# A change to a kernel

A Trainium2 kernel in raw Bass. Each change is traced through the code before it is run; then its result is given, and at the end why.

## The inputs

From the reference program:

~~~python
kernel_name = 'mk_xattn_ffn_d1_seqx_r8_817af8'
~~~

The reference program's inputs, by name, type and shape:

~~~text
x: float32 [8, 256, 128]
ctx_1024: float32 [8, 256, 128]
L0_xattn_Wi_w: float32 [8, 384]
L0_xattn_Wi_b: float32 [8]
L0_xattn_Wf_w: float32 [8, 384]
L0_xattn_Wf_b: float32 [8]
L0_xattn_gn_w: float32 [128]
L0_xattn_gn_b: float32 [128]
L0_ffn_router_w: float32 [128, 8]
L0_ffn_w1: float32 [8, 128, 128]
L0_ffn_w2: float32 [8, 128, 128]
L0_ffn_shared_gate_up: float32 [128, 256]
L0_ffn_shared_down: float32 [128, 128]
L0_ffn_shared_gate_w: float32 [128, 1]
~~~

## The kernel

This version passes the check below. Parts that the changes do not touch are left out, as marked.

~~~python
import numpy as np
from contextlib import ExitStack
import concourse.bass as bass
from concourse import mybir
B, S, D = 8, 256, 128
H, HD = 8, 16
E = 8
P = 128
C = 64
NT = B * S // P
TPB = S // P
NC = S // C
VW = HD + 1
HW = H * VW
GRP = 4
NG = NT // GRP
FIRST = (0, 2)
COUNT = (2, 6)
ROW0 = (0, 64)
BH = ROW0[1] + COUNT[1] * H
SLOTS = BH // H
LOGS = 8
EARLY = 4
QB = 4
W1P = 5
EPS = 1e-5
NEG = -1e30
NP = 3
KG = H * NP
KM = KG + NP
KE = KM + C
KR = 96
NF = B // 2
NS = E + 1
NH = E + 2
WIDE = 2 * S
K_ID = 0
K_IOTA = K_ID + P
K_ONE = K_IOTA + E
K_HALF = K_ONE + 1
K_MASK = K_HALF + TPB * H
K_COLS = K_MASK + HW
def xattn_moe(nc, x_d, ctx_d, wi_d, wf_d, bi_d, bf_d, gnw_d, gnb_d, router_d, gate_d, w1_d, w2_d, gu_d,
# ... lines 44 to 46 left out
    ALU, ACT, AX = mybir.AluOpType, mybir.ActivationFunctionType, mybir.AxisListType
    ctx = ExitStack()
    with ctx:
        def sb(name, shape, dt=f32):
            return ctx.enter_context(nc.sbuf_tensor(name, shape, dt))
        def sem(name):
            return ctx.enter_context(nc.semaphore(name))
# ... lines 54 to 95 left out
        T_EM, T_WQ, T_WK = 0, 2, 4
# ... lines 97 to 102 left out
        mr = sb("mr", [P, 2, H, S], bf16)
        qblk = sb("qblk", [P, QB, 2, H, S], f16)
        dd = sb("dd", [P, 2, TPB, H, C])
        ct = sb("ct", [P, 2, TPB, H, C])
# ... lines 107 to 139 left out
        comb = sb("comb", [P, 2, GRP, NS])
        hh = sb("hh", [P, NS, WIDE])
        ob = xs
        ident = const[:, K_ID:K_ID + P]
        iota = const[:, K_IOTA:K_IOTA + E]
        mask = const[:, K_MASK:K_MASK + HW]
        one = const[:, K_ONE:K_ONE + 1]
        neghalf = const[:, K_HALF:K_HALF + TPB * H]
        bank = [ctx.enter_context(nc.psum_tensor(f"bank{i}", [P, 512], f32)) for i in range(8)]
        pS, pP, pC, pX = bank[0], bank[1], bank[2], bank[3]
        pO, pH = bank[4:6], bank[6:8]
        pD = (pS, pP)
        def pairs_bank(b, t):
            return pH[t] if b < EARLY else pD[t]
        def scores_bank(b, t):
            return pO[0] if b < EARLY and t else pS
        QBANK = (pH[0], pO[0], pH[0], pO[0])
        CBANK = (pH[1], pO[1], pH[1], pO[1])
        ROWS = (pP, pO[0])
        FACT = (pC, pO[1])
        consts_in, gatew_in, bias_in, gn_in, ffn_in = sem("consts_in"), sem("gatew_in"), sem("bias_in"), \
            sem("gn_in"), sem("ffn_in")
        x_in = [sem(f"x_in{g}") for g in range(NG)]
        ctx_in = [sem(f"ctx_in{g}") for g in range(NG)]
        m_in, q_in = sem("m_in"), [sem(f"q_in{i}") for i in range(B // 2)]
        outer_in, w1_in, out_done = sem("outer_in"), sem("w1_in"), sem("out_done")
        g_in = [sem(f"g_in{b}") for b in range(B)]
        zeros_set, zeros_late, ones_set = sem("zeros_set"), sem("zeros_late"), sem("ones_set")
        stats1_ready, var1_ready, rstd1_ready = sem("stats1_ready"), sem("var1_ready"), sem("rstd1_ready")
        shift1_ready = [sem(f"shift1_ready{g}") for g in range(NG)]
        q_ready = [sem(f"q_ready{g}") for g in range(NG)]
        qT_done, kT_done, qT_hi, kT_hi, qT_lo, kT_lo = (sem(n) for n in (
            "qT_done", "kT_done", "qT_hi", "kT_hi", "qT_lo", "kT_lo"))
        qT_copied = sem("qT_copied")
        wgT_done, wgT_copied, wg_split = sem("wgT_done"), sem("wgT_copied"), sem("wg_split")
        gates_done, gtok_ready, gateT_done = sem("gates_done"), sem("gtok_ready"), sem("gateT_done")
        abs_ready, exp_ready, ln_ready, forget_ready = sem("abs_ready"), sem("exp_ready"), sem("ln_ready"), \
            sem("forget_ready")
        csum_ready, gg_ready, m_ready, negR_ready, md_ready = sem("csum_ready"), sem("gg_ready"), sem("m_ready"), \
            sem("negR_ready"), sem("md_ready")
        fac_ready, em_ready = sem("fac_ready"), sem("em_ready")
        gplanes_ready, mplanes_ready, pairs_done = sem("gplanes_ready"), sem("mplanes_ready"), sem("pairs_done")
        tokT_done, tok_ready = sem("tokT_done"), sem("tok_ready")
        w1_hi, w1_lo, wr_split = sem("w1_hi"), sem("w1_lo"), sem("wr_split")
        dve_chain, pool_chain = sem("dve_chain"), sem("pool_chain")
        cen_ready, vcen_done, vx_ready, kw_ready, decay_ready = sem("cen_ready"), sem("vcen_done"), sem("vx_ready"), sem("kw_ready"), \
            sem("decay_ready")
        scores_done, ct_ready = sem("scores_done"), sem("ct_ready")
        state_done, cst_ready, intra_done, inter_done = sem("state_done"), sem("cst_ready"), sem("intra_done"), \
            sem("inter_done")
# ... lines 190 to 207 left out
        def rows_of(hf):
            return slice(ROW0[hf], ROW0[hf] + COUNT[hf] * H)
        def batches_of(hf):
            return slice(FIRST[hf], FIRST[hf] + COUNT[hf])
        def slots_of(hf):
            return slice(ROW0[hf] // H, ROW0[hf] // H + COUNT[hf])
        def part(b):
            return 1 if b >= FIRST[1] else 0
        def batch_rows(b):
            a = ROW0[part(b)] + (b - FIRST[part(b)]) * H
            return slice(a, a + H)
        def wait_root(eng, b):
            if b < LOGS:
                eng.wait_ge(root_ready, b + 1)
            else:
                eng.wait_ge(rstd_ready, b - LOGS + 1)
        def tiles_of(g):
            return slice(g * GRP, (g + 1) * GRP)
        def tokens_of(g):
            return slice(g * GRP * P, (g + 1) * GRP * P)
        @block.sync
        def _(sp):
            def load_x(g):
                sp.dma_start(xs[:, tiles_of(g), :], x_v[:, tiles_of(g), :]).then_inc(x_in[g], 16)
            def load_ctx(g):
                sp.dma_start(cx[:, tiles_of(g), :], c_v[:, tiles_of(g), :]).then_inc(ctx_in[g], 16)
            def q_planes(i, part):
                if i % 2:
                    sp.wait_ge(zeros_late, QB - 1)
                else:
                    sp.wait_ge(zeros_set, 1)
                    sp.wait_ge(zeros_late, 1)
                sp.wait_ge(qT_hi, i + 1)
                sp.wait_ge(qT_lo, i + 1)
                if i >= 2:
                    sp.wait_ge(scores_done, TPB * (2 * i - 2))
                k = 2 * i % QB
                for h in range(part * H // 2, (part + 1) * H // 2):
                    r = slice(h * HD, (h + 1) * HD)
                    sp.dma_start(qblk[r, k:k + 2, :, h, :],
                                 qT2[r, 2 * i:2 * i + 2])\
                        .then_inc(q_in[i], 16)
            def m_plane(i, p):
                sp.wait_ge(mplanes_ready, NP * part(2 * i) + p + 1)
                r = slice(batch_rows(2 * i).start, batch_rows(2 * i + 1).stop)
                sp.dma_start(mr[KG + p:KG + p + 1, 0:2], pm[r, p]).then_inc(m_in, 16)
            def g_rows(b):
                sp.wait_ge(outer_in, 48)
                sp.wait_ge(gplanes_ready, part(b) + 1)
                sp.dma_start(gl[0:KG, b * S:(b + 1) * S],
                             pg[batch_rows(b)].rearrange("h p s -> h (p s)")).then_inc(g_in[b], 16)
            def m_rows(i):
                sp.wait_ge(outer_in, 48)
                if i:
                    sp.wait_ge(pairs_done, TPB * 2 * i)
                m_plane(i, 0)
                m_plane(i, 1)
            def m_row(i):
                m_plane(i, 2)
            def load_outer():
                sp.dma_start(gl[0:KR, :].bitcast(u16), gl_d).then_inc(outer_in, 16)
                for k in range(2):
                    sp.dma_start(mr[0:KR, k].rearrange("k h s -> k (h s)").bitcast(u16), mr_d).then_inc(outer_in, 16)
            def load_norm():
                sp.dma_start(gnw[:, :], gnw_d).then_inc(gn_in, 16)
                sp.dma_start(gnb[:, :], gnb_d).then_inc(gn_in, 16)
            def load_up():
                sp.dma_start(w1[:, 0:E, :], w1_d.rearrange("e d f -> d e f")).then_inc(w1_in, 16)
                sp.dma_start(w1[:, E:E + 2, :], gu_d.rearrange("d (g f) -> d g f", g=2)).then_inc(w1_in, 16)
            def load_down():
                sp.dma_start(wr[:, 0:E], router_d).then_inc(ffn_in, 16)
                sp.dma_start(wr[:, E:E + 1], gate_d).then_inc(ffn_in, 16)
                sp.dma_start(w2[:, 0:E, :], w2_d.rearrange("e f d -> f e d")).then_inc(ffn_in, 16)
                sp.dma_start(w2[:, E, :], down_d).then_inc(ffn_in, 16)
            def store(f):
                if f == NF - 1:
                    sp.wait_ge(acc_half, 1)
                    sp.dma_start(o_v[:, f * GRP:f * GRP + TPB, :], ob[:, f * GRP:f * GRP + TPB]).then_inc(out_done, 16)
                else:
                    sp.wait_ge(acc_ready, NS * (f + 1))
                    sp.dma_start(o_v[:, tiles_of(f), :], ob[:, tiles_of(f)]).then_inc(out_done, 16)
            load_x(0)
            load_ctx(0)
            load_x(1)
            load_ctx(1)
            load_x(2)
            load_ctx(2)
            load_x(3)
            load_ctx(3)
            sp.dma_start(bi[:, :], bi_d).then_inc(bias_in, 16)
            sp.dma_start(bf[:, :], bf_d).then_inc(bias_in, 16)
            load_outer()
            load_norm()
            q_planes(0, 0)
            q_planes(0, 1)
            load_down()
            load_up()
            g_rows(0)
            m_rows(0)
            g_rows(1)
            m_row(0)
            q_planes(1, 0)
            q_planes(1, 1)
            m_rows(1)
            m_row(1)
            g_rows(2)
            g_rows(3)
            g_rows(4)
            g_rows(5)
            g_rows(6)
            g_rows(7)
            q_planes(2, 0)
            q_planes(2, 1)
            m_rows(2)
            m_row(2)
            q_planes(3, 0)
            q_planes(3, 1)
            m_rows(3)
            m_row(3)
            store(0)
            store(1)
# ... lines 329 to 332 left out
        def _(pool):
            G = nc.gpsimd
            chain = [0]
            def link(ins):
                chain[0] += 1
                ins.then_inc(pool_chain, 1)
                pool.wait_ge(pool_chain, chain[0])
            def root(g):
                s = tiles_of(g)
                pool.wait_ge(consts_in, 16)
                pool.wait_ge(var1_ready, g + 1)
                G.tensor_tensor(rs1[:, s], ve1[:, s], neghalf[:, 0:GRP], ALU.pow).then_inc(rstd1_ready, 1)
            def shift(g):
                s = tiles_of(g)
                pool.wait_ge(rstd1_ready, g + 1)
                G.tensor_tensor(sh1[:, s], nm1[:, s], rs1[:, s], ALU.mult).then_inc(shift1_ready[g], 1)
            def g_planes(hf):
                r = rows_of(hf)
                link(G.memset(settled[:, :], 0.0))
                pool.wait_ge(gg_ready, hf + 1)
                link(G.tensor_copy(pg[r, 0], gg[r, :]))
                link(G.tensor_tensor(gres[r, :], gg[r, :], pg[r, 0], ALU.subtract))
                link(G.tensor_copy(pg[r, 1], gres[r, :]))
                G.tensor_tensor(pg[r, 2], gres[r, :], pg[r, 1], ALU.subtract).then_inc(gplanes_ready, 1)
                pool.wait_ge(gplanes_ready, hf + 1)
            def weighted_values(b):
                k = b % 2
                pool.wait_ge(vx_ready, b * TPB // GRP + 1)
                pool.wait_ge(tok_ready, part(b) + 1)
                if b >= 2:
                    pool.wait_ge(state_done, b - 1)
                for v in range(4):
                    a = b * TPB + (1 if v == 3 else 0)
                    G.tensor_tensor(
                        kw[:, k, v, :, 0:HD], vx[:, a, :, 0:HD],
                        tok[:, T_WK + v, b, :].rearrange("p (h o) -> p h o", o=1).to_broadcast([P, H, HD]),
                        ALU.mult)
                G.tensor_copy(kw[:, k, :, :, HD], tok[:, T_WK:T_WK + 4, b, :]).then_inc(kw_ready, 1)
            def residual_bias(b):
                pool.wait_ge(gn_in, 32)
                pool.wait_ge(x_in[b * TPB // GRP], 16)
                for t in range(b * TPB, (b + 1) * TPB):
                    ins = G.tensor_tensor(xg[:, t], xs[:, t], gnb[:, :], ALU.add)
                ins.then_inc(xg_ready, 1)
            def times_weight(b):
                k = b % 2
                pool.wait_ge(gn_in, 32)
                pool.wait_ge(y_ready, b + 1)
                if b >= 2:
                    pool.wait_ge(x2_ready, b - 1)
                G.tensor_tensor(yw[:, k].rearrange("p t (h d) -> p t h d", h=H), y[:, k, :, :, 0:HD],
                                gnw[:, :].rearrange("p (o h d) -> p o h d", o=1, h=H)
                                .to_broadcast([P, TPB, H, HD]), ALU.mult).then_inc(yw_ready, 1)
            def head_root(b):
                pool.wait_ge(ve_ready, b + 1)
                if b >= 2:
                    pool.wait_ge(x2_ready, b - 1)
                G.tensor_tensor(rstd[:, b % 2], ve[:, b % 2], neghalf, ALU.pow).then_inc(rstd_ready, 1)
            def residual(b):
# ... lines 392 to 395 left out
                link(G.tensor_tensor(yh, yh, rstd[:, k].rearrange("p (m o) -> p m o", o=1)
                                     .to_broadcast([P, TPB * H, HD]), ALU.mult))
                pool.wait_ge(xg_ready, b + 1)
                s = slice(b * TPB, (b + 1) * TPB)
                G.tensor_tensor(x2[:, s], yw[:, k], xg[:, s], ALU.add).then_inc(x2_ready, 1)
            def token_root(b):
                s = slice(b * TPB, (b + 1) * TPB)
                pool.wait_ge(ve2_ready, b + 1)
                G.tensor_tensor(rs2[:, s], ve2[:, s], neghalf[:, 0:TPB], ALU.pow).then_inc(rstd2_ready, 1)
            def token_shift(b):
                s = slice(b * TPB, (b + 1) * TPB)
                pool.wait_ge(rstd2_ready, b + 1)
                G.tensor_tensor(sh2[:, s], nm2[:, s], rs2[:, s], ALU.mult).then_inc(shift2_ready, 1)
            def w1_low(i):
                n = NH // W1P
                pool.wait_ge(w1_hi, 1)
                G.tensor_tensor(w12[:, 1, i * n:(i + 1) * n], w1[:, i * n:(i + 1) * n],
                                w12[:, 0, i * n:(i + 1) * n], ALU.subtract).then_inc(w1_lo, 1)
            def clear_planes(k):
                G.memset(qblk[:, k].rearrange("p a h s -> p (a h s)").bitcast(f32), 0.0).then_inc(zeros_late, 1)
            G.memset(vx[:, :, :, HD:VW], 1.0).then_inc(ones_set, 1)
            G.memset(wk[:, :, :], 0.0).then_inc(ones_set, 1)
            G.memset(wq[:, 0:C], 0.0).then_inc(ones_set, 1)
            G.memset(ti[0:C, 0, :, :], 0.0).then_inc(ones_set, 1)
            G.memset(gtok[:, :, :, COUNT[0]:ROW0[1] // H], 0.0).then_inc(ones_set, 1)
            clear_planes(1)
            root(0)
            shift(0)
            root(1)
            root(2)
            shift(2)
            clear_planes(2)
            clear_planes(3)
            root(3)
            g_planes(0)
            weighted_values(0)
            weighted_values(1)
            g_planes(1)
            residual_bias(0)
            w1_low(0)
            weighted_values(2)
            weighted_values(3)
            times_weight(0)
            residual_bias(1)
            w1_low(1)
            w1_low(2)
            w1_low(3)
            w1_low(4)
            residual(0)
            weighted_values(4)
# ... lines 446 to 472 left out
            times_weight(5)
            residual(5)
            times_weight(6)
            token_root(5)
            token_shift(5)
            times_weight(7)
            residual(6)
            residual(7)
            token_root(6)
            token_shift(6)
            token_root(7)
            token_shift(7)
        @block.scalar
        def _(act):
            A = nc.scalar
            def exp_table():
                A.preload_act_table_set("natural_log_exp_and_others")
            def silu_table():
                A.preload_act_table_set("silu_and_others")
            def normalise(g):
                act.wait_ge(shift1_ready[g], 1)
                for t in range(g * GRP, (g + 1) * GRP):
                    ins = A.activation(q[:, t], xs[:, t], ACT.Identity, bias=sh1[:, t:t + 1],
                                       scale=rs1[:, t:t + 1])
                ins.then_inc(q_ready[g], 1)
            def ctx_high(g):
                act.wait_ge(kT_done, g + 1)
                A.copy(kT2[:, 0, tokens_of(g)], CBANK[g][:, :]).then_inc(kT_hi, 1)
            def centred(g):
                act.wait_ge(vcen_done, g + 1)
                A.copy(vx[:, tiles_of(g), :, 0:HD].rearrange("p t h d -> p (t h) d"),
                       CBANK[g][:, :].rearrange("p (m d) -> p m d", d=HD)).then_inc(vx_ready, 1)
            def q_high(g):
                act.wait_ge(qT_done, g + 1)
                A.copy(qT2[:, 2 * g:2 * g + 2, 0, :],
                       QBANK[g][:, :].rearrange("p (b s) -> p b s", b=2)).then_inc(qT_hi, 1)
            def q_copy(g):
                act.wait_ge(qT_lo, g + 1)
                A.copy(qT[:, tokens_of(g)], QBANK[g][:, :]).then_inc(qT_copied, 1)
            def magnitude(hf):
                r = rows_of(hf)
                act.wait_ge(bias_in, 32)
                act.wait_ge(gateT_done, hf + 1)
                A.activation(absf[r, :], ROWS[hf][r, S:2 * S], ACT.Abs, bias=bf[r, :]).then_inc(abs_ready, 1)
            def softplus(hf):
                r = rows_of(hf)
                act.wait_ge(abs_ready, hf + 1)
                A.activation(ef[r, :], absf[r, :], ACT.Exp, scale=-1.0).then_inc(exp_ready, 1)
                act.wait_ge(exp_ready, hf + 1)
                A.activation(lf[r, :], ef[r, :], ACT.Ln, bias=one[r, :]).then_inc(ln_ready, 1)
            def factors(hf):
                r = rows_of(hf)
                act.wait_ge(ones_set, 4)
                act.wait_ge(negR_ready, hf + 1)
                for n in range(NC - 1):
                    A.activation(wk[r, n, 0:(n + 1) * C], gg[r, 0:(n + 1) * C], ACT.Exp,
                                 bias=negR[r, n:n + 1])
                    ins = A.activation(wq[r, (n + 1) * C:(n + 2) * C], mm[r, (n + 1) * C:(n + 2) * C],
                                       ACT.Exp, bias=mm[r, (n + 1) * C - 1:(n + 1) * C], scale=-1.0)
                ins.then_inc(fac_ready, 1)
            def floor_factor(hf):
                r = rows_of(hf)
                act.wait_ge(md_ready, hf + 1)
                A.activation(em[r, :], md[r, :], ACT.Exp, scale=-1.0).then_inc(em_ready, 1)
            def decay(b, t):
                act.wait_ge(pairs_done, TPB * b + t + 1)
                if b >= 2:
                    act.wait_ge(ct_ready, TPB * (b - 2) + t + 1)
                A.activation(dd[:, b % 2, t].rearrange("p h i -> p (h i)"), pairs_bank(b, t)[:, :], ACT.Exp)\
                    .then_inc(decay_ready, 1)
            def square(b):
                act.wait_ge(y_ready, b + 1)
                if b >= 2:
                    act.wait_ge(ve_ready, b - 1)
                A.activation(sq[:, b % 2], y[:, b % 2, :, :, 0:HD].rearrange("p t h d -> p (t h) d"),
                             ACT.Square).then_inc(sq_ready, 1)
            def head_log(b):
                act.wait_ge(ve_ready, b + 1)
                if b >= 2:
                    act.wait_ge(rough_ready, b - 1)
                A.activation(lnv[:, b % 2], ve[:, b % 2], ACT.Ln).then_inc(log_ready, 1)
            def head_exp(b):
                act.wait_ge(log_ready, b + 1)
                if b >= 2:
                    act.wait_ge(root_ready, b - 1)
                A.activation(rough[:, b % 2], lnv[:, b % 2], ACT.Exp, scale=-0.5).then_inc(rough_ready, 1)
            def normalise_again(b):
                act.wait_ge(shift2_ready, b + 1)
                for t in range(b * TPB, (b + 1) * TPB):
                    ins = A.activation(xn[:, t], x2[:, t], ACT.Identity, bias=sh2[:, t:t + 1],
                                       scale=rs2[:, t:t + 1])
                ins.then_inc(xn_ready, 1)
            def w1_high():
                act.wait_ge(w1_in, 32)
                A.copy(w12[:, 0], w1[:, :, :]).then_inc(w1_hi, 1)
            def xn_high(f):
                act.wait_ge(xnT_done, f + 1)
                if f >= 2:
                    act.wait_ge(hid_done, NH * (f - 1))
                A.copy(xnT2[:, f % 2, 0], pX[:, :]).then_inc(xnT_hi, 1)
            def router_exp(f):
                act.wait_ge(lm_ready, f + 1)
                A.activation(ex[:, :], lm[:, :], ACT.Exp).then_inc(ex_ready, 1)
            def silu(f, e):
                act.wait_ge(hid_done, NH * f + e + 1)
                if f >= 1:
                    act.wait_ge(down_done, NS * (f - 1) + e + 1)
                A.activation(hh[:, e], pH[e % 2][:, :], ACT.Silu).then_inc(silu_ready, 1)
            act.dma_start(const[:, :], const_d).then_inc(consts_in, 16)
            act.dma_start(wg[0:H, :], wi_d).then_inc(gatew_in, 16)
            act.dma_start(wg[H:2 * H, :], wf_d).then_inc(gatew_in, 16)
            exp_table()
            ctx_high(0)
            normalise(0)
            ctx_high(1)
            centred(0)
            q_high(0)
            ctx_high(2)
            q_copy(0)
            centred(1)
            normalise(2)
            q_high(1)
            ctx_high(3)
            magnitude(0)
            q_copy(1)
            softplus(0)
            q_high(2)
            centred(2)
            centred(3)
            q_high(3)
            q_copy(2)
            factors(0)
            q_copy(3)
            floor_factor(0)
            magnitude(1)
            softplus(1)
            decay(0, 0)
            decay(0, 1)
            factors(1)
            decay(1, 0)
            decay(1, 1)
            floor_factor(1)
            w1_high()
            square(0)
            decay(2, 0)
            head_log(0)
            decay(2, 1)
            head_exp(0)
            square(1)
            decay(3, 0)
            decay(3, 1)
            head_log(1)
            head_exp(1)
# ... lines 626 to 630 left out
            square(3)
            decay(4, 0)
            decay(4, 1)
            head_log(3)
            decay(5, 0)
            head_exp(3)
            xn_high(0)
            decay(5, 1)
            normalise_again(2)
            router_exp(0)
            decay(6, 0)
            silu_table()
            silu(0, 0)
            square(4)
            silu(0, 1)
            exp_table()
            decay(6, 1)
            normalise_again(3)
            decay(7, 0)
            head_log(4)
            decay(7, 1)
            xn_high(1)
            head_exp(4)
# ... lines 654 to 719 left out
        def _(pe):
            PAIR = ((0, 0), (1, 0), (0, 1))
            scored, paired, paired_late, summing = [0], [-1], [-1], [0]
            def turn_weights():
                pe.wait_ge(gatew_in, 32)
                for i in range(3):
                    ins = pe.transpose(pC[:, i * 16:(i + 1) * 16], wg[:, i * D:(i + 1) * D],
                                       ident[0:2 * H, 0:2 * H])
                ins.then_inc(wgT_done, 1)
            def turn_ctx(g):
                pe.wait_ge(ctx_in[g], 16)
                if g >= 2:
                    pe.wait_ge(vx_ready, g - 1)
                for t in range(GRP):
                    ins = pe.transpose(CBANK[g][:, t * P:(t + 1) * P], cx[:, g * GRP + t], ident)
                ins.then_inc(kT_done, 1)
            def centre(g):
                pe.wait_ge(cen_ready, 1)
                pe.wait_ge(kT_lo, g + 1)
                for t in range(GRP):
                    for u in range(2):
                        ins = pe.matmul(CBANK[g][:, t * P:(t + 1) * P],
                                        kT2[:, u, (g * GRP + t) * P:(g * GRP + t + 1) * P], cen[:, :],
                                        start=(u == 0), stop=(u == 1))
                ins.then_inc(vcen_done, 1)
            def turn_q(g):
                pe.wait_ge(q_ready[g], 1)
                if g >= 2:
                    pe.wait_ge(qT_copied, g - 1)
                for t in range(GRP):
                    ins = pe.transpose(QBANK[g][:, t * P:(t + 1) * P], q[:, g * GRP + t, :], ident)
                ins.then_inc(qT_done, 1)
            def gates(hf, g):
                pe.wait_ge(wg_split, 1)
                pe.wait_ge(qT_lo, g + 1)
                pe.wait_ge(kT_lo, g + 1)
                if hf:
                    pe.wait_ge(gtok_ready, 1)
                for t in range(g * GRP, (g + 1) * GRP):
                    c = (t - FIRST[hf] * TPB) * 2 * H
                    s = slice(t * P, (t + 1) * P)
                    h = slice(t % TPB * P, (t % TPB + 1) * P)
                    for j in range(2):
                        for i, (u, v) in enumerate(PAIR):
                            src = kT2[:, u, s] if j else qT2[:, t // TPB, u, h]
                            ins = pe.matmul(pX[:, c:c + 2 * H], src, wg2[:, v, j],
                                            start=(i + j == 0), stop=(i == 2 and j == 1))
                ins.then_inc(gates_done, 1)
            def turn_gates(hf):
                pe.wait_ge(gtok_ready, hf + 1)
                if hf:
                    pe.wait_ge(ones_set, 5)
                    pe.wait_ge(qT_copied, NG)
                for i in range(2):
                    for t in range(TPB):
                        ins = pe.transpose(ROWS[hf][0:rows_of(hf).stop, (i * TPB + t) * P:(i * TPB + t + 1) * P],
                                           gtok[:, i, t, 0:slots_of(hf).stop].rearrange("p b h -> p (b h)"),
                                           ident)
                ins.then_inc(gateT_done, 1)
            def turn_factors(hf):
                r = rows_of(hf)
                pe.wait_ge(fac_ready, hf + 1)
                pe.wait_ge(em_ready, hf + 1)
                if hf:
                    pe.wait_ge(vx_ready, NG)
                else:
                    pe.wait_ge(wgT_copied, 1)
                parts = [em[r, 0:P], em[r, P:S], wq[r, 0:P], wq[r, P:S],
                         wk[r, 0, 0:P], wk[r, 1, 0:P], wk[r, 2, 0:P], wk[r, 2, P:S]]
                for i, part in enumerate(parts):
                    ins = pe.transpose(FACT[hf][:, i * COUNT[hf] * H:(i + 1) * COUNT[hf] * H], part, ident[r, r])
                ins.then_inc(tokT_done, 1)
            def pairs(b, t):
                k = b % 2
                if t == 0:
                    pe.wait_ge(g_in[b], 16)
                    pe.wait_ge(m_in, 16 * NP * (b // 2 + 1))
                if b == 0:
                    pe.wait_ge(qT_copied, 3)
                    pe.wait_ge(vx_ready, 3)
                elif b < EARLY:
                    pe.wait_ge(decay_ready, TPB * (b - 1) + t + 1)
                elif t == 0:
                    pe.wait_ge(decay_ready, TPB * b - 1)
                    pe.wait_ge(ct_ready, scored[0])
                    paired[0] = b
                else:
                    pe.wait_ge(decay_ready, TPB * b)
                    pe.wait_ge(y_ready, summing[0])
                    paired_late[0] = b
                for half in range(2):
                    n = TPB * t + half
                    a = b * S + n * C
                    ins = pe.matmul(pairs_bank(b, t)[half * C:(half + 1) * C, :], gl[0:KE, a:a + C],
                                    mr[0:KE, k, :, n * C:(n + 1) * C], start=True, stop=True)
                ins.then_inc(pairs_done, 1)
            def scores(b, t):
                k = b % 2
                if t == 0:
                    pe.wait_ge(q_in[b // 2], 16 * H)
                if b >= EARLY:
                    pe.wait_ge(decay_ready, TPB * paired[0] + 1)
                    pe.wait_ge(ct_ready, scored[0])
                elif b:
                    pe.wait_ge(ct_ready, TPB * (b - 1) + t + 1)
                elif t:
                    pe.wait_ge(gg_ready, 2)
                scored[0] += 1
                for i, (u, v) in enumerate(PAIR):
                    for half in range(2):
                        n = TPB * t + half
                        a = b * S + n * C
                        ins = pe.matmul(scores_bank(b, t)[half * C:(half + 1) * C, :], kT2[:, u, a:a + C],
                                        qblk[:, b % QB, v, :, n * C:(n + 1) * C],
                                        start=(i == 0), stop=(i == 2))
                ins.then_inc(scores_done, 1)
            def states(b):
                k = b % 2
                pe.wait_ge(kw_ready, b + 1)
                if b:
                    pe.wait_ge(ti_ready, b)
                else:
                    pe.wait_ge(tok_ready, 1)
                pe.matmul(pC[:, 0:3 * HW], cx[:, b * TPB], kw[:, k, 0:3].rearrange("p n h v -> p (n h v)"),
                          start=True, stop=False)
                pe.matmul(pC[:, 2 * HW:3 * HW], cx[:, b * TPB + 1], kw[:, k, 3].rearrange("p h v -> p (h v)"),
                          start=False, stop=True).then_inc(state_done, 1)
# ... lines 847 to 856 left out
            def intra(b, t):
                k = b % 2
                pe.wait_ge(ct_ready, TPB * b + t + 1)
                if t == 0:
                    pe.wait_ge(vx_ready, b * TPB // GRP + 1)
                    pe.wait_ge(ones_set, 4)
                    if b == 0:
                        pe.wait_ge(gg_ready, 1)
                    if paired_late[0] >= EARLY:
                        pe.wait_ge(decay_ready, TPB * paired_late[0] + 2)
                    if b >= 1:
# ... lines 868 to 875 left out
            def xn_turn(f):
                pe.wait_ge(xn_ready, 2 * (f + 1))
                if f == 0:
                    pe.wait_ge(gtok_ready, 2)
                else:
                    pe.wait_ge(lg_ready, f)
                for t in range(GRP):
                    ins = pe.transpose(pX[:, t * P:(t + 1) * P], xn[:, f * GRP + t], ident)
                ins.then_inc(xnT_done, 1)
            def logits(f):
                pe.wait_ge(wr_split, 1)
                pe.wait_ge(xnT_lo, f + 1)
                for t in range(GRP):
                    s = slice(t * P, (t + 1) * P)
                    for i, (u, v) in enumerate(PAIR):
                        ins = pe.matmul(pX[:, t * NS:(t + 1) * NS], xnT2[:, f % 2, u, s], wr2[:, v],
                                        start=(i == 0), stop=(i == 2))
                ins.then_inc(logits_done, 1)
            def hidden(f, e):
                pe.wait_ge(xnT_lo, f + 1)
                if f == 0 and e < 2:
                    pe.wait_ge(w1_lo, W1P)
                    pe.wait_ge(decay_ready, TPB * (EARLY - 1) + e + 1)
                elif e >= 2:
                    pe.wait_ge(silu_ready, NS * f + e - 1)
                elif e == 0:
                    pe.wait_ge(silu_ready, NS * f)
                else:
                    pe.wait_ge(up_ready, f)
                for i, (u, v) in enumerate(PAIR):
                    ins = pe.matmul(pH[e % 2][:, :], w12[:, u, e], xnT2[:, f % 2, v],
                                    start=(i == 0), stop=(i == 2))
                ins.then_inc(hid_done, 1)
            def down(f, e):
                n = NS * f + e
                if e < E:
                    pe.wait_ge(silu_ready, n + 1)
                else:
                    pe.wait_ge(up_ready, f + 1)
                if n >= 2:
                    pe.wait_ge(acc_ready, n - 1)
                elif n == 0:
                    pe.wait_ge(ffn_in, 16 * 4)
                    pe.wait_ge(ct_ready, TPB * EARLY)
                else:
                    pe.wait_ge(tok_ready, 2)
                if n < NF * NS - 1:
                    for t in range(GRP):
                        ins = pe.matmul(pO[n % 2][:, t * P:(t + 1) * P], hh[:, e, t * P:(t + 1) * P], w2[:, e],
                                        start=True, stop=True)
                    ins.then_inc(down_done, 1)
                else:
                    pe.wait_ge(ct_ready, TPB * B)
                    for t in range(TPB):
                        ins = pe.matmul(pO[n % 2][:, t * P:(t + 1) * P], hh[:, e, t * P:(t + 1) * P], w2[:, e],
                                        start=True, stop=True)
                    ins.then_inc(down_half, 1)
                    for t in range(TPB, GRP):
                        ins = pe.matmul(pS[:, t * P:(t + 1) * P], hh[:, e, t * P:(t + 1) * P], w2[:, e],
                                        start=True, stop=True)
                    ins.then_inc(down_done, 1)
            pe.wait_ge(consts_in, 16)
            turn_ctx(0)
            turn_weights()
            turn_ctx(1)
            centre(0)
            turn_q(0)
            turn_ctx(2)
            centre(1)
            gates(0, 0)
            turn_q(1)
            turn_ctx(3)
            turn_gates(0)
            turn_q(2)
            gates(1, 1)
            centre(2)
            centre(3)
            turn_q(3)
            gates(1, 2)
            gates(1, 3)
            turn_gates(1)
            turn_factors(0)
            pairs(0, 0)
            pairs(0, 1)
            states(0)
            pairs(1, 0)
            pairs(1, 1)
            scores(0, 0)
            inter(0)
            scores(0, 1)
            turn_factors(1)
            states(1)
            intra(0, 0)
            scores(1, 0)
            intra(0, 1)
            scores(1, 1)
            inter(1)
            pairs(2, 0)
            pairs(2, 1)
            intra(1, 0)
# ... lines 976 to 1107 left out
        def _(dve):
            V = nc.vector
            chain = [0]
            def step(ins):
                chain[0] += 1
                ins.then_inc(dve_chain, 1)
            def settle():
                dve.wait_ge(dve_chain, chain[0])
            def link(ins):
                step(ins)
                settle()
            def over(ap, n):
                m = ap.shape[1]
                return ap.rearrange("p (m o) -> p m o", o=1).to_broadcast([ap.shape[0], m, n])
            def stats(g):
                dve.wait_ge(x_in[g], 16)
                for t in range(g * GRP, (g + 1) * GRP):
                    ins = V.bn_stats(st1[:, t], xs[:, t])
                ins.then_inc(stats1_ready, 1)
            def moments(g):
                dve.wait_ge(stats1_ready, g + 1)
                for t in range(g * GRP, (g + 1) * GRP):
                    step(V.bn_aggr(mv1[:, t], st1[:, t]))
                settle()
                s = tiles_of(g)
                V.tensor_scalar(nm1[:, s], mv1[:, s, 0], -1.0, None, ALU.mult)
                V.tensor_scalar(ve1[:, s], mv1[:, s, 1], EPS, None, ALU.add).then_inc(var1_ready, 1)
            def split_gate_weights():
                dve.wait_ge(wgT_done, 1)
                V.tensor_copy(wgT[:, :, :].rearrange("p i g -> p (i g)"), pC[:, 0:48]).then_inc(wgT_copied, 1)
                dve.wait_ge(wgT_copied, 1)
                step(V.tensor_copy(wgs[:, 0], wgT[:, 0]))
                link(V.tensor_tensor(wgs[:, 1], wgT[:, 1], wgT[:, 2], ALU.add))
                link(V.tensor_copy(wg2[:, 0], wgs[:, :, :]))
                V.tensor_tensor(wg2[:, 1], wgs[:, :, :], wg2[:, 0], ALU.subtract).then_inc(wg_split, 1)
            def ctx_low(g):
                dve.wait_ge(kT_hi, g + 1)
                V.tensor_tensor(kT2[:, 1, tokens_of(g)], CBANK[g][:, :], kT2[:, 0, tokens_of(g)], ALU.subtract)\
                    .then_inc(kT_lo, 1)
            def q_low(g):
                dve.wait_ge(qT_hi, g + 1)
                V.tensor_tensor(qT2[:, 2 * g:2 * g + 2, 1, :], QBANK[g][:, :].rearrange("p (b s) -> p b s", b=2),
                                qT2[:, 2 * g:2 * g + 2, 0, :], ALU.subtract)\
                    .then_inc(qT_lo, 1)
            def normalise(g):
                dve.wait_ge(rstd1_ready, g + 1)
                for t in range(g * GRP, (g + 1) * GRP):
                    ins = V.tensor_scalar(q[:, t], xs[:, t], mv1[:, t, 0:1], rs1[:, t:t + 1], ALU.subtract, ALU.mult)
                ins.then_inc(q_ready[g], 1)
            def centring():
                dve.wait_ge(consts_in, 16)
                V.scalar_tensor_tensor(cen[:, :].rearrange("p (h d) -> p h d", h=H),
                                       mask.rearrange("p (h v) -> p h v", h=H)[:, :, 0:HD], -(HD ** -0.5),
                                       ident.rearrange("p (h d) -> p h d", h=H), ALU.mult, ALU.add)\
                    .then_inc(cen_ready, 1)
            def gate_tokens(hf):
                dve.wait_ge(gates_done, NG if hf else 1)
                n = COUNT[hf]
                src = pX[:, 0:2 * H * n * TPB].rearrange("p (b t g h) -> p b t g h", b=n, t=TPB, g=2)
                for i in range(2):
                    for t in range(TPB):
                        ins = V.tensor_copy(gtok[:, i, t, slots_of(hf)], src[:, :, t, i, :])
                ins.then_inc(gtok_ready, 1)
            def forget(hf):
                r = rows_of(hf)
                dve.wait_ge(bias_in, 32)
                dve.wait_ge(gateT_done, hf + 1)
                dve.wait_ge(abs_ready, hf + 1)
                V.tensor_scalar(mf[r, :], ROWS[hf][r, S:2 * S], bf[r, :], 0.0, ALU.add, ALU.min)\
                    .then_inc(forget_ready, 1)
            def cumulate(hf):
                r = rows_of(hf)
                dve.wait_ge(forget_ready, hf + 1)
                dve.wait_ge(ln_ready, hf + 1)
                V.tensor_tensor_scan(csum[r, :], mf[r, :], lf[r, :], 0.0, ALU.add, ALU.subtract)\
                    .then_inc(csum_ready, 1)
            def log_gate(hf):
                r = rows_of(hf)
                dve.wait_ge(csum_ready, hf + 1)
                V.scalar_tensor_tensor(gg[r, :], ROWS[hf][r, 0:S], bi[r, :], csum[r, :], ALU.add, ALU.subtract)\
                    .then_inc(gg_ready, 1)
            def running_max(hf):
                r = rows_of(hf)
                dve.wait_ge(gg_ready, hf + 1)
                V.tensor_tensor_scan(mm[r, :], gg[r, :], gg[r, :], -3e38, ALU.max, ALU.max)\
                    .then_inc(m_ready, 1)
                dve.wait_ge(m_ready, hf + 1)
                V.tensor_scalar(negR[r, :], mm[r, C - 1::C], -1.0, None, ALU.mult).then_inc(negR_ready, 1)
            def m_high(hf):
                r = rows_of(hf)
                dve.wait_ge(m_ready, hf + 1)
                V.tensor_scalar(pm[r, 0], mm[r, :], -1.0, None, ALU.mult).then_inc(mplanes_ready, 1)
                dve.wait_ge(mplanes_ready, NP * hf + 1)
                link(V.scalar_tensor_tensor(mres[r, :], mm[r, :], -1.0, pm[r, 0], ALU.mult, ALU.subtract))
                V.tensor_copy(pm[r, 1], mres[r, :]).then_inc(mplanes_ready, 1)
            def m_low(hf):
                r = rows_of(hf)
                dve.wait_ge(mplanes_ready, NP * hf + 2)
                V.tensor_tensor(pm[r, 2], mres[r, :], pm[r, 1], ALU.subtract).then_inc(mplanes_ready, 1)
            def max_of_decay(hf):
                r = rows_of(hf)
                dve.wait_ge(m_ready, hf + 1)
                V.tensor_tensor(md[r, :], csum[r, :], mm[r, :], ALU.add).then_inc(md_ready, 1)
            def token_factors(hf):
                dve.wait_ge(tokT_done, hf + 1)
                V.tensor_copy(tok[:, :, batches_of(hf)].rearrange("p i b h -> p i (b h)"),
                              FACT[hf][:, 0:8 * COUNT[hf] * H].rearrange("p (i r) -> p i r", i=8))\
                    .then_inc(tok_ready, 1)
            def weigh_scores(b, t):
                k = b % 2
                dve.wait_ge(decay_ready, TPB * b + t + 1)
                dve.wait_ge(scores_done, TPB * b + t + 1)
                if b >= 2:
                    dve.wait_ge(intra_done, TPB * (b - 2) + t + 1)
                V.scalar_tensor_tensor(ct[:, k, t].rearrange("p h i -> p (h i)"), scores_bank(b, t)[:, :],
                                       HD ** -0.5, dd[:, k, t].rearrange("p h i -> p (h i)"),
                                       ALU.mult, ALU.mult).then_inc(ct_ready, 1)
            def masked_states(b):
                dve.wait_ge(state_done, b + 1)
                if b >= 2:
                    dve.wait_ge(inter_done, b - 1)
                V.tensor_tensor(cst[:, b % 2].rearrange("p n h v -> p n (h v)"),
                                pC[:, 0:3 * HW].rearrange("p (n m) -> p n m", n=3),
                                mask.rearrange("p (o m) -> p o m", o=1).to_broadcast([P, 3, HW]),
                                ALU.mult).then_inc(cst_ready, 1)
            def between(b):
                dve.wait_ge(tok_ready, part(b) + 1)
                dve.wait_ge(inter_done, b + 1)
                if b:
# ... lines 1237 to 1241 left out
            def sums(b):
# ... lines 1243 to 1245 left out
                if b == 0:
                    dve.wait_ge(ones_set, 4)
                if b >= 2:
                    dve.wait_ge(yw_ready, b - 1)
# ... lines 1250 to 1301 left out
            def split_router():
                dve.wait_ge(ffn_in, 16 * 4)
                link(V.tensor_copy(wr2[:, 0], wr[:, :]))
                V.tensor_tensor(wr2[:, 1], wr[:, :], wr2[:, 0], ALU.subtract).then_inc(wr_split, 1)
            def xn_low(f):
                dve.wait_ge(xnT_hi, f + 1)
                V.tensor_tensor(xnT2[:, f % 2, 1], pX[:, :], xnT2[:, f % 2, 0], ALU.subtract)\
                    .then_inc(xnT_lo, 1)
            def take_logits(f):
                dve.wait_ge(logits_done, f + 1)
                if f:
                    dve.wait_ge(chosen_ready, f)
                V.tensor_copy(lg[:, :].rearrange("p t e -> p (t e)"), pX[:, 0:GRP * NS]).then_inc(lg_ready, 1)
# ... lines 1315 to 1349 left out
            def gate_up(f):
                dve.wait_ge(silu_ready, NS * (f + 1))
                dve.wait_ge(hid_done, NH * (f + 1))
                V.tensor_tensor(hh[:, E], pH[1][:, :], hh[:, E], ALU.mult).then_inc(up_ready, 1)
            def accumulate(f, e):
                n = NS * f + e
                last = n == NF * NS - 1
                if e == 0:
                    dve.wait_ge(comb_ready, f + 1)
                else:
                    dve.wait_ge(acc_ready, n)
                if last:
                    dve.wait_ge(down_half, 1)
                else:
                    dve.wait_ge(down_done, n + 1)
                for t in range(GRP):
                    a = f * GRP + t
                    if last and t == TPB:
                        ins.then_inc(acc_half, 1)
                        dve.wait_ge(down_done, n + 1)
                    src = pS if last and t >= TPB else pO[n % 2]
                    ins = V.scalar_tensor_tensor(ob[:, a], src[:, t * P:(t + 1) * P],
                                                 comb[:, f % 2, t, e:e + 1], (ob if e else x2)[:, a],
                                                 ALU.mult, ALU.add)
                ins.then_inc(acc_ready, 1)
            V.memset(qblk[:, 0].rearrange("p a h s -> p (a h s)").bitcast(f32), 0.0).then_inc(zeros_set, 1)
            centring()
            stats(0)
            moments(0)
            stats(1)
            split_gate_weights()
            ctx_low(0)
            stats(2)
            moments(1)
            moments(2)
            ctx_low(1)
            q_low(0)
            normalise(1)
            ctx_low(2)
            stats(3)
            gate_tokens(0)
            moments(3)
            q_low(1)
            ctx_low(3)
            forget(0)
            normalise(3)
            cumulate(0)
            q_low(2)
            log_gate(0)
            running_max(0)
            q_low(3)
            m_high(0)
            gate_tokens(1)
            max_of_decay(0)
            m_low(0)
            forget(1)
            token_factors(0)
            cumulate(1)
            split_router()
            log_gate(1)
            running_max(1)
            m_high(1)
            masked_states(0)
            max_of_decay(1)
            m_low(1)
            weigh_scores(0, 0)
            between(0)
            weigh_scores(0, 1)
            token_factors(1)
            masked_states(1)
            weigh_scores(1, 0)
            sums(0)
# ... lines 1422 to 1554 left out
    one = 0x3F80
# ... lines 1556 to 1564 left out
def kernel(**inputs):
# ... lines 1566 to 1572 left out
    named = [("x", a["x"]), ("ctx", a["ctx_1024"]), ("wi", a["L0_xattn_Wi_w"]), ("wf", a["L0_xattn_Wf_w"]),
             ("bi", _np.tile(a["L0_xattn_Wi_b"], SLOTS).reshape(BH, 1)),
             ("bf", _np.tile(a["L0_xattn_Wf_b"], SLOTS).reshape(BH, 1)),
             ("gnw", _np.tile(a["L0_xattn_gn_w"], (P, 1))), ("gnb", _np.tile(a["L0_xattn_gn_b"], (P, 1))),
# ... lines 1577 to 1580 left out
    for name, v in named:
        arrays[f"in_{name}"] = v
        args.append(nc.dram_tensor(f"in_{name}", v.shape, _mybir.dt.from_np(v.dtype),
                                   kind="ExternalInput").ap())
    args.append(nc.dram_tensor("out_0", (B, S, D), _mybir.dt.float32, kind="ExternalOutput").ap())
# ... lines 1586 to 1589 left out
~~~

## The check

Each version is built for the chip and then run in the instruction-level simulator with its race detector on. The run must end, and the outputs must be finite and agree with the reference within bounds. A version can fail by a data race, a semaphore race, a deadlock, NaN or inf, wrong values, a read of memory that it has not written, or a refusal by the build. The simulator fills memory that was never written with NaN and refuses most reads of bytes that still belong to an earlier tile. The race detector takes semaphore waits and drains, with what follows from them, as order. Queue order serves between TensorE's matmuls and transposes, except in the row-tile case below; on another engine it does not order a compute instruction's write after an earlier compute instruction's read, whatever the distance. It also counts as data races, when nothing orders them, two engines on one PSUM bank and 32-partition quadrant, reads included; two matmuls from different row tiles of one tiling mode into one bank and quadrant; and two Pool instructions in which different Q7 cores both read or both write the same 16 partitions, the cores being counted from each operand's start partition. A wait on an engine's compute instruction covers its earlier compute instructions. Most reads of SBUF or PSUM bytes last written under another tensor's name are refused, padding included.

## Change 1, to the kernel above

~~~diff
--- before.py
+++ after.py
@@ -152,7 +152,7 @@
         def pairs_bank(b, t):
             return pH[t] if b < EARLY else pD[t]
         def scores_bank(b, t):
-            return pO[0] if b < EARLY and t else pS
+            return pO[1] if b < EARLY and t else pS
         QBANK = (pH[0], pO[0], pH[0], pO[0])
         CBANK = (pH[1], pO[1], pH[1], pO[1])
         ROWS = (pP, pO[0])
@@ -164,7 +164,8 @@
         m_in, q_in = sem("m_in"), [sem(f"q_in{i}") for i in range(B // 2)]
         outer_in, w1_in, out_done = sem("outer_in"), sem("w1_in"), sem("out_done")
         g_in = [sem(f"g_in{b}") for b in range(B)]
-        zeros_set, zeros_late, ones_set = sem("zeros_set"), sem("zeros_late"), sem("ones_set")
+        zeros_set, zeros_late, zeros_last, ones_set = sem("zeros_set"), sem("zeros_late"), sem("zeros_last"), \
+            sem("ones_set")
         stats1_ready, var1_ready, rstd1_ready = sem("stats1_ready"), sem("var1_ready"), sem("rstd1_ready")
         shift1_ready = [sem(f"shift1_ready{g}") for g in range(NG)]
         q_ready = [sem(f"q_ready{g}") for g in range(NG)]
@@ -233,7 +234,8 @@
                 sp.dma_start(cx[:, tiles_of(g), :], c_v[:, tiles_of(g), :]).then_inc(ctx_in[g], 16)
             def q_planes(i, part):
                 if i % 2:
-                    sp.wait_ge(zeros_late, QB - 1)
+                    sp.wait_ge(zeros_late, 2)
+                    sp.wait_ge(zeros_last, 1)
                 else:
                     sp.wait_ge(zeros_set, 1)
                     sp.wait_ge(zeros_late, 1)
@@ -300,12 +302,12 @@
             load_norm()
             q_planes(0, 0)
             q_planes(0, 1)
+            m_rows(0)
+            m_row(0)
+            g_rows(0)
+            g_rows(1)
+            load_up()
             load_down()
-            load_up()
-            g_rows(0)
-            m_rows(0)
-            g_rows(1)
-            m_row(0)
             q_planes(1, 0)
             q_planes(1, 1)
             m_rows(1)
@@ -419,14 +421,14 @@
             G.memset(ti[0:C, 0, :, :], 0.0).then_inc(ones_set, 1)
             G.memset(gtok[:, :, :, COUNT[0]:ROW0[1] // H], 0.0).then_inc(ones_set, 1)
             clear_planes(1)
+            clear_planes(2)
             root(0)
             shift(0)
             root(1)
             root(2)
             shift(2)
-            clear_planes(2)
-            clear_planes(3)
             root(3)
+            shift(3)
             g_planes(0)
             weighted_values(0)
             weighted_values(1)
@@ -485,6 +487,10 @@
         @block.scalar
         def _(act):
             A = nc.scalar
+            def clear_last_planes():
+                act.wait_ge(consts_in, 16)
+                A.activation(qblk[:, QB - 1].rearrange("p a h s -> p (a h s)").bitcast(f32),
+                             one.to_broadcast([P, 2 * H * S // 2]), ACT.Copy, scale=0.0).then_inc(zeros_last, 1)
             def exp_table():
                 A.preload_act_table_set("natural_log_exp_and_others")
             def silu_table():
@@ -582,6 +588,7 @@
             act.dma_start(wg[0:H, :], wi_d).then_inc(gatew_in, 16)
             act.dma_start(wg[H:2 * H, :], wf_d).then_inc(gatew_in, 16)
             exp_table()
+            clear_last_planes()
             ctx_high(0)
             normalise(0)
             ctx_high(1)
@@ -591,23 +598,24 @@
             q_copy(0)
             centred(1)
             normalise(2)
+            magnitude(0)
+            softplus(0)
             q_high(1)
             ctx_high(3)
-            magnitude(0)
+            normalise(3)
             q_copy(1)
-            softplus(0)
             q_high(2)
+            factors(0)
             centred(2)
-            centred(3)
+            floor_factor(0)
             q_high(3)
             q_copy(2)
-            factors(0)
+            centred(3)
             q_copy(3)
-            floor_factor(0)
+            decay(0, 0)
+            decay(0, 1)
             magnitude(1)
             softplus(1)
-            decay(0, 0)
-            decay(0, 1)
             factors(1)
             decay(1, 0)
             decay(1, 1)
@@ -782,6 +790,7 @@
                 pe.wait_ge(em_ready, hf + 1)
                 if hf:
                     pe.wait_ge(vx_ready, NG)
+                    pe.wait_ge(ct_ready, scored[0])
                 else:
                     pe.wait_ge(wgT_copied, 1)
                 parts = [em[r, 0:P], em[r, P:S], wq[r, 0:P], wq[r, P:S],
@@ -823,7 +832,9 @@
                 elif b:
                     pe.wait_ge(ct_ready, TPB * (b - 1) + t + 1)
                 elif t:
-                    pe.wait_ge(gg_ready, 2)
+                    pe.wait_ge(vx_ready, NG)
+                if t and 2 <= b < EARLY:
+                    pe.wait_ge(tok_ready, 2)
                 scored[0] += 1
                 for i, (u, v) in enumerate(PAIR):
                     for half in range(2):
@@ -916,9 +927,10 @@
                     pe.wait_ge(acc_ready, n - 1)
                 elif n == 0:
                     pe.wait_ge(ffn_in, 16 * 4)
-                    pe.wait_ge(ct_ready, TPB * EARLY)
+                    pe.wait_ge(gg_ready, 2)
                 else:
                     pe.wait_ge(tok_ready, 2)
+                    pe.wait_ge(ct_ready, TPB * EARLY)
                 if n < NF * NS - 1:
                     for t in range(GRP):
                         ins = pe.matmul(pO[n % 2][:, t * P:(t + 1) * P], hh[:, e, t * P:(t + 1) * P], w2[:, e],
@@ -943,20 +955,20 @@
             turn_ctx(2)
             centre(1)
             gates(0, 0)
+            turn_gates(0)
             turn_q(1)
             turn_ctx(3)
-            turn_gates(0)
             turn_q(2)
             gates(1, 1)
             centre(2)
+            turn_q(3)
+            turn_factors(0)
             centre(3)
-            turn_q(3)
             gates(1, 2)
             gates(1, 3)
-            turn_gates(1)
-            turn_factors(0)
             pairs(0, 0)
             pairs(0, 1)
+            turn_gates(1)
             states(0)
             pairs(1, 0)
             pairs(1, 1)
@@ -1384,26 +1396,25 @@
             moments(2)
             ctx_low(1)
             q_low(0)
+            ctx_low(2)
+            gate_tokens(0)
             normalise(1)
-            ctx_low(2)
             stats(3)
-            gate_tokens(0)
             moments(3)
-            q_low(1)
-            ctx_low(3)
             forget(0)
-            normalise(3)
             cumulate(0)
-            q_low(2)
             log_gate(0)
             running_max(0)
+            q_low(1)
+            m_high(0)
+            m_low(0)
+            max_of_decay(0)
+            q_low(2)
+            ctx_low(3)
             q_low(3)
-            m_high(0)
+            token_factors(0)
             gate_tokens(1)
-            max_of_decay(0)
-            m_low(0)
             forget(1)
-            token_factors(0)
             cumulate(1)
             split_router()
             log_gate(1)
~~~

### Trace

**Step 1. Inventory of the diff.**
- `scores_bank` for b < 4, t = 1 moves from `pO[0]` to `pO[1]`.
- New semaphore `zeros_last`; odd `q_planes` wait on `zeros_late` 2 and `zeros_last` 1.
- SP: `m_rows(0)`, `m_row(0)` precede `g_rows(0)`, `g_rows(1)`; the weight loads follow.
- Pool: `clear_planes(2)` moves up, `clear_planes(3)` goes, `shift(3)` is new.
- ACT: `clear_last_planes` and `normalise(3)` are new; magnitude, factors, centred and decay are reordered.
- PE: `turn_factors(1)` gains `ct_ready >= scored[0]`; `scores(0,1)` waits on `vx_ready` 4 instead of `gg_ready` 2; a `tok_ready` 2 wait for t = 1, b = 2, 3; `down` n = 0 takes `gg_ready` 2, n = 1 gains `ct_ready` 8.
- PE order: `turn_gates(0)`, `turn_q(3)`, `turn_factors(0)` earlier, `turn_gates(1)` after `pairs(0,1)`.
- DVE: `normalise(3)` is removed; the low, gate and factor steps are reordered.

**Step 2. Clearing `qblk[:, 3]` on ACT.** Does the size fit? The slot has 2·8·256 = 4096 f16 elements, so 2048 f32; the input broadcast is 2·8·256/2 = 2048. `one` is a [P, 1] column of `const`, and `act.wait_ge(consts_in, 16)` covers its load. Copy with scale 0.0 gives 0. ScalarE may read and write SBUF. `q_planes(1, *)` writes k = 2, 3: slot 2 is the second `zeros_late` increment, slot 3 is `zeros_last`. `q_planes(0, *)` needs slots 0 and 1: `zeros_set` 1 and `zeros_late` 1, the latter from `clear_planes(1)`, which is still first. Closed.

**Step 3. `normalise(3)` on ACT.** It reads `sh1` tiles 12–15. The writer is `shift(3)`, behind `rstd1_ready` 4 from `root(3)`, and it increments `shift1_ready[3]`. `q_ready[3]` keeps a single producer. The `rs1` read is covered through shift's wait on `rstd1_ready`.

**Step 4. Does the front part deadlock?** PE: `gates(0,0)`, then `turn_gates(0)` needs `gtok_ready` 1. DVE reaches `gate_tokens(0)` after `ctx_low(2)`, which needs `ctx_high(2)` and `turn_ctx(2)`, earlier on PE. `turn_q(1)` needs DVE `normalise(1)`, just after `gate_tokens(0)`. ACT `magnitude(0)` needs `gateT_done` 1, already issued by PE. DVE `forget(0)` to `running_max(0)` need only `magnitude(0)` and `softplus(0)`.

`turn_q(3)` needs `q_ready[3]` and `qT_copied` 2; `q_copy(1)` needs `q_low(1)`, after `running_max(0)`. `turn_factors(0)` needs `factors(0)` and `floor_factor(0)`; ACT passes `centred(2)` first, whose `centre(2)` is issued before. `max_of_decay(0)` precedes `q_low(2)`. `centre(3)` needs `ctx_low(3)`, whose `ctx_high(3)` is early. `gates(1,3)` needs `q_low(3)`, which needs `q_high(3)` after `turn_q(3)`. `token_factors(0)` needs `tokT_done` 1, issued before `centre(3)`. No cycle appears.

**Step 5. `pairs(0, *)` before `turn_gates(1)`.** It needs `g_in[0]` 16 and `m_in` 48. SP gives three increments of 16 from `m_rows(0)` and `m_row(0)`, from `mplanes_ready` 1, 2, 3, then `g_rows(0)` from `gplanes_ready` 1. None needs half 1. Banks: `pH[0]` last held `turn_q(2)`, freed by `qT_copied` 3; `pH[1]` last held `centre(2)`, freed by `vx_ready` 3. Both waits are in `pairs` for b = 0. ACT's `decay(0, *)` before `magnitude(1)` matches the PE order, so no cycle.

**Step 6. Bank `pO[0]`.** Turns 1 and 3 of q use it, then `turn_gates(1)` behind `qT_copied` 4. Its readers are `magnitude(1)`, `forget(1)` and `log_gate(1)`; `forget` waits on `abs_ready` 2. The next writer is `down` n = 0, with `gg_ready` 2. That covers all of them, so dropping `ct_ready` 8 there is closed by `pe.wait_ge(gg_ready, 2)`.

**Step 7. Bank `pO[1]`, in PE order.** `centre(3)` is read by `centred(3)`, giving `vx_ready` 4. `scores(0,1)` waits for 4: good. It is read by `weigh_scores(0,1)`, which gives `ct_ready` 2. `turn_factors(1)` writes `FACT[1]` = `pO[1]`; `scored[0]` is 2 after `scores(0,0)` and `scores(0,1)`, so it waits for `ct_ready` 2: good. Its reader is DVE's `token_factors(1)`, raising `tok_ready` to 2.

**Step 8. Which access comes next in `pO[1]`?** The unchanged PE order is `turn_factors(1)`, `states(1)`, `intra(0,0)`, `scores(1,0)`, `intra(0,1)`, `scores(1,1)`. `scores_bank(1, 1)` is now `pO[1]`. Does anything make it wait for `token_factors(1)`? The new guard is `if t and 2 <= b < EARLY`, false for b = 1. Its own wait is `ct_ready >= TPB * (b - 1) + t + 1` = 2. DVE order is `weigh_scores(0, 1)` (`ct_ready` 2), then `token_factors(1)`, so value 2 comes before the factor read.

**Step 9. Is the order implied by an intervening PE wait?** `states(1)`: `kw_ready` 2 comes from `weighted_values(1)`, which needs only `tok_ready` 1; `ti_ready` 1 comes from `between(0)`, before `weigh_scores(0,1)`. `scores(1,0)`: `ct_ready` 1. `intra(0, *)`: `ct_ready` 1 and 2, `vx_ready` 1, `ones_set` 4, `gg_ready` 1; `paired_late[0]` is -1. The end of `intra` is left out; its printed waits give nothing about `tok_ready` 2. `q_in[0]` is waited on only at t = 0 and comes from SP work that knows nothing of tokens. `inter(0)` is before `turn_factors(1)`.

So the PE write of `scores(1,1)` to both halves of `pO[1]`, columns 0–511, is unordered with DVE's read of `FACT[1][:, 0:384]` (8·6·8 = 384). As the Trainium skill on PSUM puts it, a TensorE write and a VectorE access to one bank and quadrant at once collide, and PSUM is to be semaphore-guarded by bank and quadrant. In the old code these were different banks, `pO[0]` and `pO[1]`.

**Step 10. Remaining places.** `scores(2,1)` and `scores(3,1)` wait for `tok_ready` 2, which comes too late for b = 1. `down` n = 1 waits for `ct_ready` 8, the last early read of `pO[1]`: closed. `split_router` waits for `ffn_in` 64; SP reaches `load_down` without needing half 1: closed.

**Step 11. Weighing.** No deadlock or unwritten read was found. The one open place is `pO[1]` between `turn_factors(1)`/`token_factors(1)` and `scores(1,1)`, where no printed wait separates the read from the overwrite. If PE ran ahead far enough, the factors would also be wrong, but the detector should report the unordered pair first. The forecast is a data race; only the unseen end of `intra` could alter it.

Verdict before the run: it fails with a data race (chance of passing: 10 in 100).

### Result

The version failed with a data race.

~~~text
PsumBankConflict: PSUM bank conflict (core 0): PE WRITE(bank5) and the earlier DVE READ(bank5) both use PSUM bank 5, partitions 0-31, and nothing orders them: the earlier instruction is DVE instruction #96 and engine PE is only synchronized with DVE instructions through #95.
Prior Instruction I-2300 : DVE TensorCopy wait:S[tokT_done]>=2 out=[dt.float32@tok_set+16:[[512, 128], [64, 8], [1, 48]]] in=[dt.float32@bank5_set:[[512, 128], [1, 384]]]  update:S[tok_ready]++1
Current Instruction I-1153 :  PE Matmult wait:S[ct_ready]>=2 out=[dt.float32@bank5_set:[[512, 64], [1, 512]]] in=[dt.float16@qblk_set+4224:[[16384, 128], [256, 8], [1, 64]], dt.float16@kT2_set+384:[[4096, 128], [1, 64]]] start_tensor_calc=True stop_tensor_calc=False tile_size=(128, 64) tile_position=(0, 0) 
  Fi
~~~

## Trying a fix

Steps 8 and 9 found this fault: bank5 is `pO[1]`, I-2300 is `token_factors(1)`, and I-1153 is `scores(1, 1)`, waiting only for `ct_ready>=2`. The new guard starts at b = 2, one batch late. It must supply `tok_ready` 2 at b = 1, where `FACT[1]` is first overwritten.

~~~diff
--- before.py
+++ after.py
@@ -834,5 +834,5 @@
                 elif t:
                     pe.wait_ge(vx_ready, NG)
-                if t and 2 <= b < EARLY:
+                if t and 1 <= b < EARLY:
                     pe.wait_ge(tok_ready, 2)
                 scored[0] += 1
~~~

`scores(1, 1)` now waits for the increment made by `token_factors(1)` itself, so its write follows that read in every partition. The new risk is a deadlock, but `turn_factors(1)`, `scores(0, 1)` and `inter(0)` come earlier on PE, and the factor and decay work needs nothing from `scores(1, 1)`. The wait at b = 0 stays absent, rightly. What remains is a second fault hidden behind the first, perhaps in left-out lines. Chance of passing: 88 in 100.

The patched version passed the check.

The run confirms that with the wait at b = 1 the check finds no race, deadlock or second fault; the patched version was not run on a chip. The patch cures the fault, because `tok_ready` 2 is raised by the factor copy itself. It gives up the overlap of `scores(1, 1)` with `token_factors(1)` and takes back no line of the change.

## Why change 1 failed

The deciding rule is in both the check's text and the Trainium skill's PSUM page: two engines on one bank and quadrant need an order. Before the change, the t = 1 scores of `b < EARLY` went to `pO[0]`, so they were in another bank than the factors of `turn_factors(1)`.

That page describes a real hardware collision, with status 1004 and wrong reads. A chip would be harmed if the accesses overlap; that timing is not run. The write could also replace factors not yet copied.

The trace in hindsight. The forecast was right, by the right cause. Steps 8 and 9 decided it, and they hold. Step 9 leaned on left-out lines of `intra` and `between` (it marked only the end of `intra` as open; `inter(0)` it rightly set aside by its place before `turn_factors(1)`); the message settles that none of them gave PE an order after #96. Step 6's "The next writer is `down` n = 0" also rests partly on the unseen banks of `inter` and `intra`. The patched version passed, which bears out the conclusions of steps 4, 5 and 10 for the check, not for a chip.

To carry over. When a change moves a PSUM output to another bank, list every writer and reader of the new bank in queue order and test the guard for each loop index, the first one after the other user included; a wait on an engine's earlier instruction does not cover the read that follows it.
